# A change to a kernel

A Trainium2 kernel in raw Bass. Each change is traced through the code before it is run; then its result is given, and at the end why.

## The kernel

This version passes the check below. Parts that the changes do not touch are left out, as marked.

~~~python
from contextlib import ExitStack
import concourse.bass as bass
import numpy as np
from concourse import mybir
F32 = mybir.dt.float32
F32R = mybir.dt.float32r
BF16 = mybir.dt.bfloat16
I32 = mybir.dt.int32
U32 = mybir.dt.uint32
ALU = mybir.AluOpType
ACT = mybir.ActivationFunctionType
AX = mybir.AxisListType
P = 128
N_NODES = 1250
D = 1024
NT = -(-N_NODES // P)
NPAD = NT * P
LAST = N_NODES - (NT - 1) * P
KD = D // P
HALF = 512
# ... lines 21 to 24 left out
N_EDGES = 21250
ET = -(-N_EDGES // P)
RING = 8
# ... lines 28 to 34 stand in the diff
KH = HID // P
E1 = 8
TSLOTS = -(-((N_NODES + E1 * (P - 1)) // P) // 2) * 2
# ... lines 38 to 42 left out
MOEG = [(7, 3), (0, 4), (4, 3)]
MOE_POS = [0, 3, 7]
SUMROW = LAST
# ... lines 46 to 48 left out
SPLIT_Y = 2 * E0 * len(MOEG)
SPLIT_ROOT = SPLIT_Y + 2 * REL
SPLIT_GATE = SPLIT_ROOT + 2
SPLIT_TOP = SPLIT_GATE + 2
# ... lines 53 to 62 left out
A_UP = A_LIN + NT
A_Y = A_UP + E0 * KH * len(MOEG)
V_PRE = 0
V_DEC = 1
V_ROUTE = V_DEC + 2 * NT
V_DOWN = V_ROUTE + len(TOKG) + 1
V_ROOT = V_DOWN + E0 * 2 * NT
V_GATE0 = V_ROOT + 2 * NT
V_GATE = V_GATE0 + 2 * NT
V_ROUTE2 = V_GATE + 2 * NT
V_PRE2 = V_ROUTE2 + len(TOKG) + 1
# ... lines 74 to 83 stand in the diff
        def sb(name, shape, dt=F32):
            return ctx.enter_context(nc.sbuf_tensor(name, shape, dt))
        def sem(name):
            return ctx.enter_context(nc.semaphore(name))
# ... lines 88 to 90 left out
        y_dram = dram("y_rows", (NPAD, REL, D))
        inv_dram = dram("inv_count", (NPAD, REL))
        x3_dram = dram("x3_rows", (NPAD, D))
        gate0_dram = dram("gate0_rows", (NPAD, D))
        xn_dram = dram("xn_rows", (NPAD, D))
# ... lines 96 to 102 stand in the diff
            at[region] = base
            base += 4 * n
        sb("arena", [P, sum(size.values())])
        def place(name, region, shape, dt=F32, skip=0):
            return nc.alloc_sbuf_tensor_at(name, shape, dt, offset=at[region] + 4 * skip)
        X = place("X", "x", [P, NT, D])
        XT = place("XT", "xt", [P, KD, NPAD])
        U = place("U", "u", [P, NT * D])
# ... lines 111 to 117 stand in the diff
        xl = place("xl", "u", [P, KD, NPAD], F32R)
        wh = place("wh", "w", [P, 8, HALF], F32R)
        wl = place("wl", "w", [P, 8, HALF], F32R, skip=8 * HALF)
        raw = place("raw", "room", [P, 8, HALF])
        score_rows = place("score_rows", "xn", [8, NPAD])
        score_rows2 = place("score_rows2", "u", [8, NPAD])
        hh = place("hh", "xn", [P, KH, HALF], F32R)
        hl = place("hl", "os", [P, KH, HALF], F32R)
# ... lines 126 to 132 stand in the diff
        gate0_tile = place("gate0_tile", "w", [P, 2, D], skip=6 * D)
        u_rows = X
        hT = U[:, 0:KE * NPAD].rearrange("p (c n) -> p c n", c=KE)
# ... lines 136 to 148 left out
        e_key = scratch(ET)
        e_hot = scratch(NT * ET)
        e_cum = scratch(NT * ET)
        e_pos = scratch(ET)
        e_lane = scratch(ET)
        e_slot = scratch(ET)
# ... lines 155 to 157 left out
        e_pack = e_key
        perm_lane = room[:, :, 0:P]
        perm_val = room[:, :, P:P + 2 * SLOTS]
        iota_free = sb("iota_free", [P, SLOTS])
        iota_part = sb("iota_part", [P, 1])
# ... lines 163 to 169 stand in the diff
        l_w = sb("l_w", [P, SLOTS])
        l_src = sb("l_src", [P, SLOTS], I32)
        l_row8 = sb("l_row8", [P, SLOTS], I32)
        l_rel = sb("l_rel", [P, SLOTS])
        l_row = sb("l_row", [P, SLOTS])
        l_tile = sb("l_tile", [P, SLOTS], I32)
        l_inv_at = sb("l_inv_at", [P, SLOTS], I32)
        l_inv = sb("l_inv", [P, SLOTS])
        l_tmp = sb("l_tmp", [P, SLOTS])
# ... lines 179 to 185 stand in the diff
        prei = sb("prei", [P, 2, NT], I32)
        stats = sb("stats", [P, 2, 2, 6])
        mv = sb("mv", [P, NT, 2])
        std = sb("std", [P, NT])
        rstd = sb("rstd", [P, NT])
        b_enc = sb("b_enc", [P, KE])
# ... lines 192 to 198 stand in the diff
        b_route = sb("b_route", [P, E0])
        w_route2 = sb("w_route2", [P, KD, E1])
        b_route2 = sb("b_route2", [P, 2, E1])
        logits = sb("logits", [P, NT, 8])
        top = sb("top", [P, NT, 8])
# ... lines 204 to 222 left out
        b_rgcn = XN[:, 1, :]
        b_gate = XN[:, 0, :]
# ... lines 225 to 239 left out
        tok_raw2 = [place("tok_raw2_0", "xt", [P, KH, HALF], skip=16 * HALF), place("tok_raw2_1", "xn", [P, KH, HALF])]
        last_rows = [W[:].rearrange("p b (c n) -> p (b c) n", n=D)[:, m, :] for m in range(8)] + [XN[:, m, :] for m in range(NT - 8)]
        moe_rows = XT[:].rearrange("p k n -> p (k n)").rearrange("p (m n) -> p m n", m=NT)
        pairs = [ctx.enter_context(nc.psum_tensor(f"pair{i}", [P, D], F32)) for i in range(4)]
        banks = [pairs[i // 2][:, (i % 2) * HALF:(i % 2 + 1) * HALF] for i in range(8)]
# ... lines 245 to 250 stand in the diff
        def sems(n, *names):
            return [[sem(f"{x}{i}") for i in range(n)] for x in names]
        edges_in, consts_in, bias_in, pad_zero = map(sem, ("edges_in", "consts_in", "bias_in", "pad_zero"))
        (x_in,) = sems(3, "x_in")
        w_in, tok_rows_in, tok_bias_in = sems(2, "w_in", "tok_rows_in", "tok_bias_in")
# ... lines 256 to 261 stand in the diff
        room_zero = sem("room_zero")
        iota_done, consts_ready = sem("iota_done"), sem("consts_ready")
        stats_ready, std_ready, xn_ready = sem("stats_ready"), sem("std_ready"), sem("xn_ready")
        t_full, t_read = sem("t_full"), sem("t_read")
        a_full, a_read = sem("a_full"), sem("a_read")
        v_full, v_read = sem("v_full"), sem("v_read")
# ... lines 268 to 271 left out
        at_ready, issued = sem("at_ready"), sem("issued")
        hot1_ready = sem("hot1_ready")
        hot_ready, slot_added = sem("hot_ready"), sem("slot_added")
        slot_summed = sem("slot_summed")
        inv_ready, inv_stored = sem("inv_ready"), sem("inv_stored")
        inv_in, inv_kept, inv_listed = sem("inv_in"), sem("inv_kept"), sem("inv_listed")
# ... lines 278 to 286 left out
        csum_ready = sem("csum_ready")
        tok_high_ready = sem("tok_high_ready")
# ... lines 289 to 295 stand in the diff
        uh_ready = sem("uh_ready")
        (tiles_in,) = sems(2, "tiles_in")
# ... lines 298 to 305 left out
        def os_uses(k, n):
            return (n - k + 3) // 4
        @block.sync
        def _(sp):
            for dst, src in ((e_dst, a["dst"]), (e_src, a["src"]), (e_typ, a["edge_type_8"]), (e_w, a["edge_weight"])):
                sp.dma_start(dst, src.rearrange("(p t) -> p t", t=ET)).then_inc(edges_in, 16)
            tiles = a["x"][0:(NT - 1) * P, :].rearrange("(m p) d -> p m d", p=P)
            for i in range(2):
                lo, hi = (0, 4) if i == 0 else (4, NT - 1)
# ... lines 315 to 319 left out
            def wide(ap):
                return ap.rearrange("(k p) n -> p k n", p=P)
# ... lines 322 to 344 left out
            with sp.Fori(0, E0) as e:
                for g in range(len(MOEG)):
                    i = len(MOEG) * e + g
                    sp.wait_ge(wl_ready, 16 * i + 1)
                    src = a["L0_ffn_w1"][bass.ds(e, 1), :, :].rearrange("e (k p) n -> p (e k) n", p=P)
                    sp.dma_start(raw[:], src).then_inc(raw_in, 16)
                    sp.wait_ge(wl_ready, 16 * i + 9)
                    for h in range(2):
                        src = a["L0_ffn_w2"][bass.ds(e, 1), :, h * HALF:(h + 1) * HALF].rearrange("e (k p) n -> p (e k) n", p=P)
                        sp.dma_start(raw[:, h * KH:(h + 1) * KH, :], src).then_inc(raw_in, 16)
            def relation(r, h):
                src = a["L1_gnn_weight"][bass.ds(r, 1), :, h * HALF:(h + 1) * HALF]
                sp.dma_start(raw[:], src.rearrange("r (k p) n -> p (r k) n", p=P)).then_inc(raw_in, 16)
            sp.wait_ge(wl_ready, 8 * SPLIT_Y + 1)
            relation(0, 0)
            sp.wait_ge(stats_ready, 3)
            sp.dma_start(x3_dram.rearrange("(m p) d -> p m d", p=P), X[:]).then_inc(x3_stored, 16)
            sp.wait_ge(wl_ready, 8 * SPLIT_Y + 9)
            relation(0, 1)
            with sp.Fori(1, REL) as r:
                for h in range(2):
                    sp.wait_ge(wl_ready, 16 * r + (8 * SPLIT_Y + 8 * h + 1))
                    relation(r, h)
            sp.wait_ge(t_read, T_LN3 + 2 * NT)
            sp.dma_start(b_rgcn, a["L1_gnn_bias"].partition_broadcast(P)).then_inc(bias_in, 16)
            sp.dma_start(b_gate, a["L1_gnn_b_gate"].partition_broadcast(P)).then_inc(bias_in, 16)
# ... lines 371 to 385 stand in the diff
                sp.dma_start(x3_tile[:, m % 2, :], x3_dram[m * P:(m + 1) * P, :]).then_inc(tiles_in[m % 2], 16)
                sp.dma_start(gate0_tile[:, m % 2, :], gate0_dram[m * P:(m + 1) * P, :]).then_inc(tiles_in[m % 2], 16)
            def weights(new, loads, arrived):
                sp.sem_inc(sp_turn, 1)
                with sp.If(new != 0):
                    for dst, src in loads:
                        sp.dma_start(dst, src).then_inc(arrived, 16)
                with sp.Else():
                    sp.sem_inc(arrived, 16 * len(loads))
# ... lines 395 to 414 left out
        def _(pool):
# ... lines 416 to 430 left out
            pool.memset(room[:], 0.0).then_inc(room_zero, 1)
            pool.wait_ge(list_zero, 16)
            pool.wait_ge(scatter_ready, 1)
            for n, t in enumerate(range(ET - SCATTERED, ET)):
                if n:
# ... lines 436 to 455 stand in the diff
            for s in range(SLOTS):
                if s >= RING0:
                    pool.wait_ge(slot_summed, s + 1)
                pool.indirect_dma_start(rows_h2[:, s % RING0, :], None, h2_dram,
                                        bass.IndirectOffsetOnAxis(ap=l_src[:, s:s + 1], axis=0)
                                        ).then_inc(rows_in[s % RING0], 16)
            pool.wait_ge(inv_stored, 16)
            pool.wait_ge(a_full, A_Y + 1)
            inv_rows = inv_dram.rearrange("n (r o) -> (n r) o", o=1)
            with pool.Fori(0, SLOTS // RING) as i:
                pool.tensor_copy(at_ring[:, 0, :], l_inv_at[:, bass.ds(RING * i, RING)]).then_inc(at_ready, 1)
                pool.wait_ge(at_ready, i + 1)
                pool.sem_inc(issued, 1)
                for k in range(RING):
                    pool.indirect_dma_start(inv_ring[:, k:k + 1], None, inv_rows,
                                            bass.IndirectOffsetOnAxis(ap=at_ring[:, 0, k:k + 1], axis=0)
                                            ).then_inc(inv_in, 16)
                pool.wait_ge(inv_in, 16 * RING * (i + 1))
                pool.sem_inc(issued, 1)
                pool.tensor_copy(l_inv[:, bass.ds(RING * i, RING)], inv_ring[:, :]).then_inc(inv_kept, 1)
# ... lines 476 to 488 stand in the diff
                    pool.sem_inc(issued, 1)
                    pool.tensor_copy(at_ring[:, 0, b:b + 1], tok_list[:, bass.ds(2 * i + b, 1)]).then_inc(at_ready, 1)
                    pool.wait_ge(at_ready, rounds + 2 * i + b + 1)
                    pool.sem_inc(issued, 1)
# ... lines 493 to 496 left out
            for k in range(4):
                pool.wait_ge(os_out[k], 16 * os_uses(k, total))
# ... lines 499 to 503 left out
        def _(pe):
            mm = nc.tensor.matmul
# ... lines 506 to 517 left out
            def transpose_x(base):
                for m in range(NT):
                    pe.wait_ge(xn_ready, (base_ln[base]) * NT + m + 1)
                    row = last_rows[m] if base == T_LN4 else XN[:, m % 2, :]
# ... lines 522 to 609 left out
            def expert(e, sum_constants=False):
                for g, (m0, tiles) in enumerate(MOEG):
# ... lines 612 to 644 left out
                    if g == 0 and sum_constants:
                        pe.wait_ge(v_read, 2 * NT * e + V_DOWN + 2 * tiles)
                        for h in range(2):
                            cols = slice(h * HALF, (h + 1) * HALF)
# ... lines 649 to 656 left out
            def split_unit(u, bank, full, read, base):
                for m in range(NT):
                    cols = slice(m * P, (m + 1) * P)
                    pe.wait_ge(read, base + (m - 1))
                    for k in range(KD):
                        if m == 0:
                            pe.wait_ge(wl_ready, 8 * u + (k + 2))
                        o = bank[m % 2]
                        mm(o, xh[:, k, cols], wh[:, k, :], start=(k == 0), stop=False)
                        mm(o, xl[:, k, cols], wh[:, k, :], start=False, stop=False)
                        last = mm(o, xh[:, k, cols], wl[:, k, :], start=False, stop=(k == KD - 1))
                        if m == NT - 1 and k < KD - 1:
                            last.then_inc(w_free, 1)
                    last.then_inc(full, 1)
# ... lines 671 to 693 stand in the diff
                    transpose4(T_U + 2 * m + j, [u_rows[:, m, (4 * j + q) * P:(4 * j + q + 1) * P] for q in range(4)])
            transpose_u(0)
            for m in range(NT):
# ... lines 697 to 699 left out
                for h in range(2):
                    q = V_GATE + 2 * m + h
                    pe.wait_ge(v_read, q - 1)
                    for k in range(KD):
                        if m == 0:
                            pe.wait_ge(gate_l_ready, 8 * h + k + 1)
# ... lines 706 to 773 left out
        def _(act):
            def copy(dst, src, func=ACT.Copy, **kw):
                return nc.scalar.activation(dst, src, func, **kw)
# ... lines 777 to 854 left out
            def split_h(u, full, group):
                act.wait_ge(raw_in, 16 * u + (RAW_Y + 16))
                for k in range(KD):
                    if k < KD - 1:
                        act.wait_ge(w_free, 7 * u + (FREE_Y - 7 + k + 1))
                    else:
                        act.wait_ge(full, group)
                    piece_h(k)
            with act.Fori(0, REL) as r:
                for h in range(2):
                    for m in range(NT):
# ... lines 866 to 870 left out
                        act.wait_ge(os_out[k], 16 * (2 * NT // 4) * r + 16 * (n // 4))
                        act.wait_ge(a_full, 2 * NT * r + (A_Y + j + 1))
                        copy(OS[:, k, :], a_bank[(A_Y + j) % 2][:]).then_inc(a_read, 1)
# ... lines 874 to 894 stand in the diff
                    act.wait_ge(t_full, q + 1)
# ... lines 896 to 903 stand in the diff
            roots(4)
            for m in range(NT):
                act.wait_ge(xn_ready, 3 * NT + m + 1)
# ... lines 907 to 912 left out
            def take(n, parity, dst, func=ACT.Copy):
                act.wait_ge(t_full, n + (T_SLOT + 1))
                copy(dst, tok_bank[parity][:].rearrange("p (q n) -> p q n", q=4), func).then_inc(tok_high_ready, 1)
# ... lines 916 to 934 left out
            def tok_slot_step(i, b, final=False):
                s = 2 * i + b
                if not final:
                    at = slot_new[0:1, s + 1:s + 2] if isinstance(i, int) else slot_new[0:1, bass.ds(s + 1, 1)]
# ... lines 939 to 964 left out
        def _(dve):
            v = nc.vector
            steps = [0]
            def link(ins):
                steps[0] += 1
                ins.then_inc(dve_step, 1)
                dve.wait_ge(dve_step, steps[0])
# ... lines 972 to 984 left out
            def normalise(n, base, kept=False, split=False):
                dve.wait_ge(std_ready, n)
                link(v.reciprocal(rstd[:], std[:]))
                for m in range(NT):
                    if m >= 2 and not kept:
                        dve.wait_ge(t_full, base + 2 * m - 2)
                    row = last_rows[m] if kept else XN[:, m % 2, :]
                    v.tensor_scalar(row, X[:, m, :], mv[:, m, 0:1], rstd[:, m:m + 1],
                                    ALU.subtract, ALU.mult).then_inc(xn_ready, 1)
# ... lines 994 to 996 left out
                    x_low(NT - 1, base)
            def keep_scores(q, n, rows):
# ... lines 999 to 1005 stand in the diff
                link(last)
                link(v.tensor_tensor_scan(cum, onehot, onehot, 0.0, ALU.add, ALU.max))
                ends = cum.rearrange("p (g t) -> p g t", t=cols)[:, :, cols - 1]
                v.memset(pre[:, 2, 0:1], 0.0)
                v.tensor_copy(pre[:, 2, 1:groups], ends[:, 0:groups - 1])
                link(v.tensor_copy(pre[:, 0, gs], ends))
# ... lines 1012 to 1020 stand in the diff
                v.sem_inc(v_read, 1)
                link(v.scalar_tensor_tensor(pre[:, 3, gs], pre[:, 7, gs], 1.0, pre[:, 2, gs], ALU.subtract, ALU.subtract))
                for g in range(groups):
                    part = slice(g * cols, (g + 1) * cols)
                    last = v.scalar_tensor_tensor(onehot[:, part], cum[:, part], pre[:, 3, g:g + 1], onehot[:, part], ALU.add, ALU.mult)
                v.scalar_tensor_tensor(tmp, key, float(groups), far, ALU.is_ge, ALU.mult)
                link(last)
                link(v.tensor_reduce(pos, onehot.rearrange("p (g t) -> p t g", t=cols), AX.X, ALU.add))
                link(v.tensor_tensor(pos, pos, tmp, ALU.add))
# ... lines 1030 to 1044 left out
            v.tensor_scalar(pad_mask[:, 1:2], pad_mask[:, 0:1], -1.0, 1.0, ALU.mult, ALU.add).then_inc(consts_ready, 1)
# ... lines 1046 to 1050 left out
            def first_ln():
                for m in range(NT):
                    if m in (0, 4, NT - 1):
                        dve.wait_ge(x_in[(0, 4, NT - 1).index(m)], 16)
# ... lines 1055 to 1061 stand in the diff
            link(v.tensor_copy(e_lane, e_dst))
            link(v.tensor_scalar(e_dst, e_t0, 7, None, ALU.arith_shift_right))
            link(v.tensor_copy(e_slot, e_dst))
            link(v.scalar_tensor_tensor(e_pack, e_src, float(REL), e_typ, ALU.mult, ALU.add))
# ... lines 1066 to 1072 left out
            v.sem_inc(scatter_ready, 1)
            dve.wait_ge(list_zero, 16)
            def permute(t, k, first=False):
                if not first:
                    dve.wait_ge(perm_done, t - 3)
                col = (lambda ap: ap[:, t:t + 1]) if isinstance(t, int) else (lambda ap: ap[:, bass.ds(t, 1)])
# ... lines 1079 to 1098 left out
            def make_hots(lo):
                col = lambda ap: ap[:, lo:lo + BATCH]
                ks = slice(lo % RING, lo % RING + BATCH)
                def wide(ap, n):
                    return ap.unsqueeze(2).broadcast_to([P, BATCH, n])
# ... lines 1104 to 1106 left out
                v.tensor_tensor(hot1[:, ks, :], iota(P), wide(col(l_row), P), ALU.is_equal).then_inc(hot1_ready, 1)
            tile_regs = [dve.alloc_register(f"tile{k}") for k in range(BATCH)]
            def add_slots(lo):
                regs = [tile_regs[s % BATCH] for s in range(lo, lo + BATCH)]
                dve.reg_load(regs, l_tile[0:1, lo:lo + BATCH])
                tiles = [dve.snap(r, min_val=0, max_val=NT - 1) for r in regs]
                for s, t in zip(range(lo, lo + BATCH), tiles):
                    dve.wait_ge(slot_summed, RING0 + s + 1)
                    if s > 0:
# ... lines 1116 to 1124 stand in the diff
                make_hots(lo)
            v.memset(agg, 0.0).then_inc(agg_zero, 1)
            dve.wait_ge(agg_zero, 1)
            for lo in range(0, SLOTS, BATCH):
                if lo in LIN_AT:
                    m = LIN_AT.index(lo)
                    dve.wait_ge(slot_added, lo)
                    dve.wait_ge(a_full, A_LIN + m + 1)
                    v.tensor_tensor(agg[:, m, :], a_bank[(A_LIN + m) % 2][:], agg[:, m, :], ALU.add).then_inc(a_read, 1)
                    dve.wait_ge(a_read, A_LIN + m + 1)
# ... lines 1135 to 1137 left out
            dve.wait_ge(slot_added, SLOTS)
# ... lines 1139 to 1145 left out
            for m in range(NT):
                for h in range(2):
                    q = V_DEC + 2 * m + h
                    cols = slice(h * HALF, (h + 1) * HALF)
# ... lines 1150 to 1192 left out
            def expert(e, final=False):
# ... lines 1194 to 1201 left out
                for g, (m0, tiles) in enumerate(MOEG):
                    i = len(MOEG) * e + g
                    sum_group = m0 + tiles == NT
                    for c in range(KH):
# ... lines 1206 to 1210 left out
                        high = hh[:, c, 0:tiles * P]
                        dve.wait_ge(a_read, KH * i + (A_UP + c + 1))
                        if sum_group:
                            col = (NT - 1 - m0) * P + SUMROW
# ... lines 1215 to 1222 left out
                    for m in range(m0, m0 + tiles):
                        for h in range(2):
                            j = 2 * (MOE_POS[g] + m - m0) + h
                            cols = slice(h * HALF, (h + 1) * HALF)
# ... lines 1227 to 1239 left out
                    if final and g > 0:
                        dve.wait_ge(v_read, 2 * NT * e + V_DOWN + 2 * (MOE_POS[g] + tiles))
# ... lines 1242 to 1248 left out
            def split_l(u):
                for k in range(KD):
                    piece_l(u, k)
# ... lines 1252 to 1301 stand in the diff
                    u_low(m + 1)
                dve.wait_ge(tiles_in[b], 32 * (m // 2) + 32)
                link(v.tensor_scalar(xn_tile[:, b, :], x3_tile[:, b, :], mv[:, m, 0:1], rstd[:, m:m + 1], ALU.subtract, ALU.mult))
                dve.wait_ge(tanh_ready, m + 1)
                link(v.tensor_tensor(mixed[:, b, :], mixed[:, b, :], xn_tile[:, b, :], ALU.subtract))
                for h in range(2):
                    q = V_GATE + 2 * m + h
                    cols = slice(h * HALF, (h + 1) * HALF)
                    dve.wait_ge(v_full, q + 1)
                    v.tensor_tensor(gate0_tile[:, b, cols], gate0_tile[:, b, cols], v_bank[q % 2][:], ALU.add).then_inc(v_read, 1)
                dve.wait_ge(v_read, V_GATE + 2 * m + 2)
# ... lines 1313 to 1453 left out
~~~

## The check

Each version is built for the chip and then run in the instruction-level simulator with its race detector on. The run must end, and the outputs must be finite and agree with the reference within bounds. A version can fail by a data race, a semaphore race, a deadlock, NaN or inf, wrong values, a read of memory that it has not written, or a refusal by the build. The simulator fills memory that was never written with NaN and refuses most reads of bytes that still belong to an earlier tile. The race detector takes semaphore waits and drains, with what follows from them, as order. Queue order serves between TensorE's matmuls and transposes, except in the row-tile case below; on another engine it does not order a compute instruction's write after an earlier compute instruction's read, whatever the distance. It also counts as data races, when nothing orders them, two engines on one PSUM bank and 32-partition quadrant, reads included; two matmuls from different row tiles of one tiling mode into one bank and quadrant; and two Pool instructions in which different Q7 cores both read or both write the same 16 partitions, the cores being counted from each operand's start partition. A wait on an engine's compute instruction covers its earlier compute instructions. Most reads of SBUF or PSUM bytes last written under another tensor's name are refused, padding included.

## Change 1, to the kernel above

~~~diff
--- before.py
+++ after.py
@@ -28,7 +28,12 @@
 RING0 = 16
 BATCH = 4
 SCATTERED = 47
-SLOTS = -(-((N_EDGES + NT * (P - 1)) // P) // RING) * RING
+PAIRS = (N_EDGES + NT * (2 * P - 1)) // (2 * P)
+SLOTS = 2 * PAIRS
+RING1 = 5
+CHANGE, END = 8, 16
+UNIT_SLOTS = 4 * (NT - 1) + CHANGE
+assert SLOTS % RING == 0 and 4 * UNIT_SLOTS + END - CHANGE == SLOTS
 REL = 8
 E0 = 4
 HID = 512
@@ -74,10 +79,13 @@
 V_LIST2 = V_PRE2 + 1
 V_SLOT = V_LIST2 + 1
 O_Y = NT
-O_GATE0 = O_Y + 2 * NT * REL
-O_MOE = O_GATE0 + 2 * NT
+O_MOE = O_Y + 2 * NT * REL
 RAW_Y = 16 * 3 * E0 * len(MOEG)
 FREE_Y = 13 * E0 * len(MOEG)
+def halved(s):
+    return s % 6 != 5
+def halved_before(s):
+    return s - s // 6
 def build(nc, a, out):
     ctx = ExitStack()
     with ctx:
@@ -96,7 +104,7 @@
         moe_dram = dram("moe_rows", (TSLOTS * P, D))
         list_rows = (P - 1) * SLOTS + (int(NOWHERE) >> 7) + ET
         list_dram = dram("list_rows", (list_rows + 1, 2))
-        size = dict(x=NT * D, xt=NT * D, u=NT * D, w=8 * D, room=4 * D, xn=2 * D, os=4 * HALF)
+        size = dict(x=NT * D, xt=NT * D, u=NT * D, w=8 * D, room=4 * D, xn=2 * D, os=4 * HALF, b2=D, hot=RING * P, sel=P)
         base = -(-nc.sbuf_base // 32) * 32
         at = {}
         for region, n in size.items():
@@ -111,7 +119,6 @@
         W = place("W", "w", [P, 2, 8 * HALF])
         room = place("room", "room", [P, 4, D])
         rows_h2 = XT[:].rearrange("p k n -> p (k n)")[:, 0:RING0 * EMBP].rearrange("p (b n) -> p b n", n=EMBP)
-        rows_y = W[:].rearrange("p b (c n) -> p (b c) n", n=D)
         XN = place("XN", "xn", [P, 2, D])
         OS = place("OS", "os", [P, 4, HALF])
         xh = place("xh", "xt", [P, KD, NPAD], F32R)
@@ -126,7 +133,14 @@
         h_raw = place("h_raw", "os", [P, KH, HALF])
         gate_h = [place(f"gate_h{h}", r, [P, 8, HALF], F32R) for h, r in enumerate(("xt", "u"))]
         gate_l = [place(f"gate_l{h}", r, [P, 8, HALF], F32R, skip=8 * HALF) for h, r in enumerate(("xt", "u"))]
-        raw1 = [place(f"raw1_{h}", r, [P, 4, HALF], skip=16 * HALF) for h, r in enumerate(("xt", "u"))]
+        gate_raw = [place(f"gate_raw{h}", r, [P, 8, HALF], skip=8 * HALF) for h, r in enumerate(("xt", "u"))]
+        unit_raw = place("unit_raw", "w", [P, 8, HALF], skip=8 * HALF)
+        y_at = [("room", i * D) for i in range(4)] + [("xn", D)]
+        rows_y = [place(f"rows_y{i}", r, [P, D], skip=n) for i, (r, n) in enumerate(y_at)]
+        low_y = [place(f"low_y{i}", r, [P, D], F32R, skip=n) for i, (r, n) in enumerate(y_at)]
+        high_y = [place("high_y0", "b2", [P, D], F32R), place("high_y1", "os", [P, D], F32R, skip=2 * HALF)]
+        hot01 = place("hot01", "hot", [P, RING, P], F32R)
+        hot_inv = place("hot_inv", "sel", [P, P])
         uh = place("uh", "w", [P, 2, KD, P], F32R)
         ul = place("ul", "w", [P, 2, KD, P], F32R, skip=2 * D)
         x3_tile = place("x3_tile", "w", [P, 2, D], skip=4 * D)
@@ -163,7 +177,7 @@
         ident = sb("ident", [P, P])
         before = sb("before", [P, P])
         ones = sb("ones", [P, P])
-        sel_sum = sb("sel_sum", [P, P])
+        sel_sum = place("sel_sum", "sel", [P, P])
         pad_mask = sb("pad_mask", [P, 3])
         eps = sb("eps", [P, 1])
         l_pack = sb("l_pack", [P, SLOTS], I32)
@@ -179,7 +193,7 @@
         at_ring = sb("at_ring", [P, 2, RING], I32)
         inv_ring = sb("inv_ring", [P, RING])
         hot = XN[:, 0, :].rearrange("p (c n) -> p c n", n=P)
-        hot1 = sb("hot1", [P, RING, P], BF16)
+        hot1 = place("hot1", "hot", [P, RING, P], BF16)
         hotr = sb("hotr", [P, RING, REL], BF16)
         count = sb("count", [P, NT, REL])
         pre = sb("pre", [P, 8, NT])
@@ -192,7 +206,7 @@
         b_up = sb("b_up", [P, E0 * KH])
         g_up = sb("g_up", [P, E0 * KH])
         g_up2 = sb("g_up2", [P, E0 * KH])
-        b2_rows = sb("b2_rows", [E0, D])
+        b2_rows = place("b2_rows", "b2", [E0, D])
         w_route = sb("w_route", [P, KD, E0])
         route_h = sb("route_h", [P, KD, E0], F32R)
         route_l = sb("route_l", [P, KD, E0], F32R)
@@ -245,6 +259,7 @@
         a_bank, v_bank, t_bank = banks[0:2], banks[2:4], banks[4:6]
         sum_bank = [banks[2], banks[3], banks[6], banks[7]]
         list_bank = banks[6]
+        sum_pair = [pairs[0], pairs[2], pairs[3]]
         perm_iota = banks[7][:, 0:SLOTS]
         sum_iota = banks[4][:, 0:P]
         tok_bank = banks[4:7]
@@ -256,6 +271,12 @@
         xn_stored = sem("xn_stored")
         (os_out,) = sems(4, "os_out")
         (rows_in,) = sems(RING0, "rows_in")
+        (y_in,) = sems(RING1, "y_in")
+        (gate0_out,) = sems(2, "gate0_out")
+        (unit_in,) = sems(2, "unit_in")
+        (gate_in,) = sems(4, "gate_in")
+        u_init = sem("u_init")
+        high_ready, low_ready, hot_inv_ready = sem("high_ready"), sem("low_ready"), sem("hot_inv_ready")
         agg_zero = sem("agg_zero")
         list_zero, scatter_ready, scattered, list_in = map(sem, ("list_zero", "scatter_ready", "scattered", "list_in"))
         (moe_in,) = sems(NT, "moe_in")
@@ -289,7 +310,7 @@
         x3_stored = sem("x3_stored")
         route_parts_ready = sem("route_parts_ready")
         xh_ready = sem("xh_ready")
-        raw_in, raw1_in = sem("raw_in"), sem("raw1_in")
+        raw_in = sem("raw_in")
         w_free = sem("w_free")
         wh_ready, wl_ready = sem("wh_ready"), sem("wl_ready")
         gate_h_ready, gate_l_ready = sem("gate_h_ready"), sem("gate_l_ready")
@@ -371,15 +392,33 @@
             root = [a["L1_gnn_root"][:, h * HALF:(h + 1) * HALF] for h in range(2)]
             bottom = [a["L1_gnn_w_gate"][D:2 * D, h * HALF:(h + 1) * HALF] for h in range(2)]
             top = [a["L1_gnn_w_gate"][0:D, h * HALF:(h + 1) * HALF] for h in range(2)]
-            for u, src in zip(range(SPLIT_ROOT, SPLIT_TOP + 1), root + bottom + top):
-                sp.wait_ge(wl_ready, 8 * u + 1)
-                sp.dma_start(raw[:], wide(src)).then_inc(raw_in, 16)
+            sp.wait_ge(wl_ready, 8 * SPLIT_ROOT + 1)
+            sp.dma_start(raw[:], wide(root[0])).then_inc(raw_in, 16)
+            def next_unit(j, src):
+                sp.wait_ge(w_free, FREE_Y + 7 * (2 * REL + j) - 3)
+                sp.dma_start(unit_raw[:, 0:4, :], wide(src[0:4 * P, :])).then_inc(unit_in[0], 16)
+                sp.wait_ge(v_full, V_ROOT + j * NT)
+                sp.dma_start(unit_raw[:, 4:8, :], wide(src[4 * P:8 * P, :])).then_inc(unit_in[1], 16)
+            def gate0_out_tile(n):
+                h, m = divmod(n, NT)
+                sp.wait_ge(v_read, V_GATE0 + n + 1)
+                sp.dma_start(gate0_dram[m * P:(m + 1) * P, h * HALF:(h + 1) * HALF], OS[:, n % 2, :]).then_inc(gate0_out[n % 2], 16)
+            next_unit(1, root[1])
+            next_unit(2, bottom[0])
+            for n in range(NT - 2):
+                gate0_out_tile(n)
+            next_unit(3, bottom[1])
+            for n in range(NT - 2, 2 * NT - 2):
+                gate0_out_tile(n)
             sp.wait_ge(v_full, V_GATE)
-            for j in range(2):
-                sp.dma_start(raw1[j][:], wide(top[1][4 * j * P:4 * (j + 1) * P, :])).then_inc(raw1_in, 16)
-            sp.wait_ge(slot_summed, RING0 + 2 * SLOTS)
-            for k in range(4):
-                sp.wait_ge(os_out[k], 16 * os_uses(k, O_MOE))
+            for h in range(2):
+                for j in range(2):
+                    rows = slice(4 * j * P, 4 * (j + 1) * P)
+                    sp.dma_start(gate_raw[h][:, 4 * j:4 * j + 4, :], wide(top[h][rows, :])).then_inc(gate_in[2 * h + j], 16)
+            for n in range(2 * NT - 2, 2 * NT):
+                gate0_out_tile(n)
+            for k in range(2):
+                sp.wait_ge(gate0_out[k], 16 * NT)
             for m in range(NT):
                 if m >= 2:
                     sp.wait_ge(mixed_ready, m - 1)
@@ -436,20 +475,6 @@
                     pool.wait_ge(perm_done, n * (PERMUTED - 8) // SCATTERED)
                 pool.indirect_dma_start(list_dram, bass.IndirectOffsetOnAxis(ap=e_at[:, t:t + 1], axis=0),
                                         e_rec[:, t, :], None).then_inc(scattered, 16)
-            def gather_slots(table, at_list, rows, done, rounds_done):
-                with pool.Fori(0, SLOTS // (2 * RING)) as i:
-                    for half in range(2):
-                        pool.tensor_copy(at_ring[:, half, :], at_list[:, bass.ds(2 * RING * i + half * RING, RING)]).then_inc(at_ready, 1)
-                        for k in range(RING):
-                            if k % BATCH == 0:
-                                pool.wait_ge(slot_summed, done + 2 * RING * i + half * RING + k + BATCH + RING0 - RING)
-                                pool.sem_inc(issued, 1)
-                            if k == 0:
-                                pool.wait_ge(at_ready, rounds_done + 2 * i + half + 1)
-                                pool.sem_inc(issued, 1)
-                            pool.indirect_dma_start(rows(k), None, table,
-                                                    bass.IndirectOffsetOnAxis(ap=at_ring[:, half, k:k + 1], axis=0)
-                                                    ).then_inc(rows_in[k], 16)
             pool.wait_ge(list_ready, 1)
             for k in range(4):
                 pool.wait_ge(os_out[k], 16 * os_uses(k, NT))
@@ -476,13 +501,25 @@
                 pool.wait_ge(inv_kept, i + 1)
                 pool.sem_inc(issued, 1)
             pool.sem_inc(inv_listed, 1)
+            pool.wait_ge(x3_stored, 16)
+            pool.wait_ge(xn_ready, 3 * NT)
+            pool.wait_ge(bias_in, 48)
+            for m in range(NT):
+                pool.tensor_copy(u_rows[:, m, :], b_rgcn).then_inc(u_init, 1)
+            pool.wait_ge(u_init, NT)
+            pool.wait_ge(wl_ready, 8 * SPLIT_ROOT + 9)
             for k in range(4):
-                pool.wait_ge(os_out[k], 16 * os_uses(k, O_GATE0))
-            pool.wait_ge(v_full, V_GATE)
-            gather_slots(y_dram.rearrange("n r d -> (n r) d"), l_row8, lambda k: rows_y[:, k, :], SLOTS, SLOTS // RING)
+                pool.wait_ge(os_out[k], 16 * os_uses(k, O_MOE))
+            y_rows = y_dram.rearrange("n r d -> (n r) d")
+            for s in range(SLOTS):
+                if s >= RING1:
+                    pool.wait_ge(slot_summed, RING0 + SLOTS + s - RING1 + 1)
+                pool.indirect_dma_start(rows_y[s % RING1][:], None, y_rows,
+                                        bass.IndirectOffsetOnAxis(ap=l_row8[:, s:s + 1], axis=0)
+                                        ).then_inc(y_in[s % RING1], 16)
             pool.wait_ge(tok_list_ready, 1)
             pool.wait_ge(xn_stored, 16 * NT)
-            rounds = 2 * SLOTS // RING
+            rounds = SLOTS // RING
             with pool.Fori(0, TSLOTS // 2) as i:
                 for b in range(2):
                     pool.wait_ge(t_full, T_SLOT + 3 * (2 * i + b) - 4)
@@ -671,23 +708,49 @@
             with pe.Fori(0, REL) as r:
                 for h in range(2):
                     split_unit(2 * r + (SPLIT_Y + h), [a_bank[(A_Y + j) % 2] for j in range(2)], a_full, a_read, 2 * NT * r + (A_Y + h * NT))
+            def sum_slot(s):
+                p = s // 2
+                if s % 2 == 0 and p >= 3:
+                    pe.wait_ge(slot_added, SLOTS + p - 2)
+                o = sum_pair[p % 3]
+                first, last = s % 2 == 0, s % 2 == 1
+                if halved(s):
+                    pe.wait_ge(hot1_ready, SLOTS // BATCH + s // BATCH + 1)
+                    pe.wait_ge(low_ready, halved_before(s) + 1)
+                    hot_s, high, low = hot01[:, s % RING, :], high_y[halved_before(s) % 2], low_y[s % RING1]
+                    for h in range(2):
+                        cols = slice(h * HALF, (h + 1) * HALF)
+                        mm(o[:, cols], hot_s, high[:, cols], start=first, stop=False)
+                    for h in range(2):
+                        cols = slice(h * HALF, (h + 1) * HALF)
+                        done = mm(o[:, cols], hot_s, low[:, cols], start=False, stop=last)
+                else:
+                    pe.wait_ge(hot_inv_ready, s // 6 + 1)
+                    pe.wait_ge(y_in[s % RING1], 16 * (s // RING1 + 1))
+                    for h in range(2):
+                        cols = slice(h * HALF, (h + 1) * HALF)
+                        done = mm(o[:, cols], hot_inv[:], rows_y[s % RING1][:, cols], start=first, stop=last)
+                done.then_inc(slot_summed, 1)
+            pe.wait_ge(a_read, A_Y + 2 * NT * REL)
             for j in range(4):
-                split_unit(SPLIT_ROOT + j, [v_bank[(V_ROOT + i) % 2] for i in range(2)], v_full, v_read, V_ROOT + j * NT)
-            pe.wait_ge(v_read, V_GATE)
-            def slot_sum2(i, k, first=False):
-                done = SLOTS + RING * i + k
-                if not first or k >= 4:
-                    pe.wait_ge(slot_added, done - 3)
-                pe.wait_ge(hot_ready, done + 1)
-                pe.wait_ge(rows_in[k], 16 * i + 16 * (SLOTS // RING0) + 16)
-                pair = pairs[(k + 1) % 4]
-                mm(pair[:, 0:HALF], hot[:, k, :], rows_y[:, k, 0:HALF], start=True, stop=True)
-                mm(pair[:, HALF:D], hot[:, k, :], rows_y[:, k, HALF:D], start=True, stop=True).then_inc(slot_summed, 1)
-            for k in range(RING):
-                slot_sum2(0, k, first=True)
-            with pe.Fori(1, SLOTS // RING) as i:
-                for k in range(RING):
-                    slot_sum2(i, k)
+                for m in range(NT):
+                    cols = slice(m * P, (m + 1) * P)
+                    o = v_bank[(V_ROOT + j * NT + m) % 2]
+                    pe.wait_ge(v_read, V_ROOT + j * NT + m - 1)
+                    for k in range(KD):
+                        if m == 0:
+                            pe.wait_ge(wl_ready, 8 * (SPLIT_ROOT + j) + (k + 2))
+                        mm(o, xh[:, k, cols], wh[:, k, :], start=(k == 0), stop=False)
+                        mm(o, xl[:, k, cols], wh[:, k, :], start=False, stop=False)
+                        last = mm(o, xh[:, k, cols], wl[:, k, :], start=False, stop=(k == KD - 1))
+                        if k == KD - 1:
+                            last.then_inc(v_full, 1)
+                        elif m == NT - 1:
+                            last.then_inc(w_free, 1)
+                        if m > 0 and k % 2 == 1:
+                            sum_slot(UNIT_SLOTS * j + 4 * (m - 1) + k // 2)
+                for s in range(CHANGE if j < 3 else END):
+                    sum_slot(UNIT_SLOTS * j + 4 * (NT - 1) + s)
             pe.wait_ge(agg_ready, 2)
             def transpose_u(m):
                 for j in range(2):
@@ -874,21 +937,27 @@
                         act.wait_ge(a_read, 2 * NT * r + (A_Y + j + 1))
                         act.dma_start(y_dram[m * P:(m + 1) * P, bass.ds(r, 1), h * HALF:(h + 1) * HALF],
                                       OS[:, k:k + 1, :]).then_inc(os_out[k], 16)
-            for j in range(4):
-                for m in range(NT):
-                    if m == NT - 1 and j < 3:
-                        split_h(SPLIT_ROOT - SPLIT_Y + j + 1, v_full, V_ROOT + (j + 1) * NT)
-                    if j >= 2:
-                        act.wait_ge(v_read, V_ROOT + j * NT + m + 1)
-                        k = (O_GATE0 + (j - 2) * NT + m) % 4
-                        act.dma_start(gate0_dram[m * P:(m + 1) * P, (j - 2) * HALF:(j - 1) * HALF], OS[:, k, :]).then_inc(os_out[k], 16)
-            act.wait_ge(v_full, V_GATE)
-            act.wait_ge(raw_in, RAW_Y + 16 * (SPLIT_TOP - SPLIT_Y + 1))
-            for k in range(KD):
-                copy(gate_h[0][:, k, :], raw[:, k, :]).then_inc(gate_h_ready, 1)
-            act.wait_ge(raw1_in, 32)
-            for k in range(KD):
-                copy(gate_h[1][:, k, :], raw1[k // 4][:, k % 4, :]).then_inc(gate_h_ready, 1)
+            act.wait_ge(inv_listed, 1)
+            for s in range(SLOTS):
+                if halved(s):
+                    n = halved_before(s)
+                    act.wait_ge(y_in[s % RING1], 16 * (s // RING1 + 1))
+                    if n >= 2:
+                        before_s = next(t for t in range(s - 1, -1, -1) if halved(t) and halved_before(t) == n - 2)
+                        act.wait_ge(slot_summed, RING0 + SLOTS + before_s + 1)
+                    copy(high_y[n % 2][:], rows_y[s % RING1][:], scale=l_inv[:, s:s + 1]).then_inc(high_ready, 1)
+                j, at = divmod(s + 1, UNIT_SLOTS)
+                if at == 0 and j < 4:
+                    for k in range(KD):
+                        if k % 4 == 0:
+                            act.wait_ge(unit_in[k // 4], 16 * j)
+                        copy(wh[:, k, :], unit_raw[:, k, :]).then_inc(wh_ready, 1)
+                if s in (SLOTS - 6, SLOTS - 1):
+                    h = (0, 1)[s == SLOTS - 1]
+                    for k in range(KD):
+                        if k % 4 == 0:
+                            act.wait_ge(gate_in[2 * h + k // 4], 16)
+                        copy(gate_h[h][:, k, :], gate_raw[h][:, k, :]).then_inc(gate_h_ready, 1)
             for m in range(NT):
                 for j in range(2):
                     q = T_U + 2 * m + j
@@ -896,8 +965,6 @@
                     if m >= 2:
                         act.wait_ge(v_full, V_GATE + 2 * m - 2)
                     copy(uh[:, m % 2, 4 * j:4 * j + 4, :], t_bank[q % 2][:].rearrange("p (q n) -> p q n", q=4)).then_inc(uh_ready, 1)
-                if m == 0:
-                    act.wait_ge(gate_l_ready, KD)
                 if m >= 2:
                     act.wait_ge(mixed_ready, m - 1)
                 nc.scalar.activation(mixed[:, m % 2, :], u_rows[:, m, :], ACT.Tanh).then_inc(tanh_ready, 1)
@@ -999,7 +1066,7 @@
                 for g, (lo, cnt) in enumerate(TOKG):
                     dve.wait_ge(v_full, q + g + 1)
                     v.tensor_copy(rows[0:n, lo:lo + cnt], v_bank[(q + g) % 2][0:n, 0:cnt]).then_inc(v_read, 1)
-            def sort(key, groups, cols, onehot, cum, pos, bank, full, tmp, far, between=lambda: None):
+            def sort(key, groups, cols, onehot, cum, pos, bank, full, tmp, far, between=lambda: None, rows=P):
                 gs = slice(0, groups)
                 for g in range(groups):
                     last = v.tensor_scalar(onehot[:, g * cols:(g + 1) * cols], key, float(g), None, ALU.is_equal)
@@ -1012,9 +1079,9 @@
                 v.tensor_tensor(pre[:, 1, gs], pre[:, 0, gs], pre[:, 2, gs], ALU.subtract).then_inc(counts_ready, 1)
                 between()
                 dve.wait_ge(v_full, full + 1)
-                link(v.tensor_scalar(prei[:, 0, gs], bank[:, 16:16 + groups], float(P - 1), None, ALU.add))
-                link(v.tensor_scalar(prei[:, 1, gs], prei[:, 0, gs], 7, None, ALU.arith_shift_right))
-                link(v.tensor_copy(pre[:, 4, gs], prei[:, 1, gs]))
+                link(v.tensor_scalar(prei[:, 0, gs], bank[:, 16:16 + groups], float(rows - 1), None, ALU.add))
+                link(v.tensor_scalar(prei[:, 1, gs], prei[:, 0, gs], rows.bit_length() - 1, None, ALU.arith_shift_right))
+                link(v.tensor_scalar(pre[:, 4, gs], prei[:, 1, gs], float(rows // P), None, ALU.mult))
                 link(v.tensor_tensor_scan(pre[:, 5, gs], pre[:, 4, gs], pre[:, 4, gs], 0.0, ALU.add, ALU.max))
                 link(v.tensor_tensor(pre[:, 6, gs], pre[:, 5, gs], pre[:, 4, gs], ALU.subtract))
                 link(v.scalar_tensor_tensor(pre[:, 7, gs], pre[:, 6, gs], float(P), bank[:, 0:groups], ALU.mult, ALU.add))
@@ -1055,7 +1122,7 @@
                     last = ln_stats(m)
                 last.then_inc(stats_ready, 1)
                 normalise(1, T_LN1)
-            sort(e_key, NT, ET, e_hot, e_cum, e_pos, v_bank[0], V_PRE, e_lane, e_slot, first_ln)
+            sort(e_key, NT, ET, e_hot, e_cum, e_pos, v_bank[0], V_PRE, e_lane, e_slot, first_ln, 2 * P)
             slot_groups(l_tile[:], l_tmp[:], SLOTS, NT)
             link(v.tensor_copy(e_t0, e_pos))
             link(v.tensor_scalar(e_dst, e_t0, P - 1, None, ALU.bitwise_and))
@@ -1116,9 +1183,6 @@
                         dve.wait_ge(slot_added, s)
                     v.tensor_tensor(agg[:, bass.ds(t, 1), :], sum_bank[s % 4][:].rearrange("p (o n) -> p o n", o=1),
                                     agg[:, bass.ds(t, 1), :], ALU.add).then_inc(slot_added, 1)
-            def make_hot(i, k):
-                col = (lambda ap: ap[:, RING * i + k:RING * i + k + 1]) if isinstance(i, int) else (lambda ap: ap[:, bass.ds(RING * i + k, 1)])
-                v.tensor_scalar(hot[:, k, :], iota_free[:, 0:P], col(l_row), col(l_inv), ALU.is_equal, ALU.mult).then_inc(hot_ready, 1)
             dve.wait_ge(t_read, T_LN1 + 2 * NT)
             link(v.tensor_copy(sum_iota, iota_free[:, 0:P]))
             for lo in range(0, RING, BATCH):
@@ -1252,50 +1316,95 @@
             with dve.Fori(0, REL) as r:
                 for h in range(2):
                     split_l(2 * r + (SPLIT_Y + h + 1))
+            pair_regs = [dve.alloc_register(f"pair_tile{k}") for k in range(BATCH)]
+            def pair_tiles(lo):
+                dve.reg_load(pair_regs, l_tile[0:1, lo:lo + BATCH])
+                return [dve.snap(r, min_val=0, max_val=NT - 1) for r in pair_regs[0::2]]
+            def serve(s):
+                if s % BATCH == 0:
+                    if s >= RING:
+                        dve.wait_ge(slot_summed, RING0 + SLOTS + s - BATCH)
+                    ks = slice(s % RING, s % RING + BATCH)
+                    row = l_row[:, s:s + BATCH].unsqueeze(2).broadcast_to([P, BATCH, P])
+                    at = iota_free[:, 0:P].unsqueeze(1).broadcast_to([P, BATCH, P])
+                    v.tensor_tensor(hot01[:, ks, :], at, row, ALU.is_equal).then_inc(hot1_ready, 1)
+                if halved(s):
+                    n = halved_before(s)
+                    dve.wait_ge(high_ready, n + 1)
+                    v.scalar_tensor_tensor(low_y[s % RING1][:], rows_y[s % RING1][:], l_inv[:, s:s + 1],
+                                           high_y[n % 2][:].bitcast(F32), ALU.mult, ALU.subtract).then_inc(low_ready, 1)
+                else:
+                    if s >= 6:
+                        dve.wait_ge(slot_summed, RING0 + SLOTS + s - 5)
+                    v.tensor_scalar(hot_inv[:], iota_free[:, 0:P], l_row[:, s:s + 1], l_inv[:, s:s + 1],
+                                    ALU.is_equal, ALU.mult).then_inc(hot_inv_ready, 1)
+            def add_pair(p, tile, evicted):
+                dve.wait_ge(slot_summed, RING0 + SLOTS + 2 * p + 2)
+                dve.wait_ge(slot_added, SLOTS + p)
+                dve.wait_ge(v_read, V_ROOT + evicted)
+                v.tensor_tensor(u_rows[:, bass.ds(tile, 1), :], sum_pair[p % 3][:].rearrange("p (o n) -> p o n", o=1),
+                                u_rows[:, bass.ds(tile, 1), :], ALU.add).then_inc(slot_added, 1)
+            def evict(q, added):
+                j, m = divmod(q, NT)
+                o = v_bank[(V_ROOT + q) % 2]
+                cols = slice((j % 2) * HALF, (j % 2 + 1) * HALF)
+                dve.wait_ge(v_full, V_ROOT + q + 1)
+                if j < 2:
+                    dve.wait_ge(slot_added, SLOTS + added)
+                    v.tensor_tensor(u_rows[:, m, cols], o[:], u_rows[:, m, cols], ALU.add).then_inc(v_read, 1)
+                else:
+                    n = q - 2 * NT
+                    if n >= 2:
+                        dve.wait_ge(gate0_out[n % 2], 16 * (n // 2))
+                    v.tensor_tensor(OS[:, n % 2, :], o[:], b_gate[:, cols], ALU.add).then_inc(v_read, 1)
+            AHEAD = 3
+            tiles = {}
+            def step(s, evicted):
+                if s % BATCH == 2:
+                    tiles[0], tiles[1] = pair_tiles(s - 2)
+                if s % 2 == 0 and s > 0:
+                    add_pair((s - 2) // 2, tiles[((s - 2) // 2) % 2], min(evicted, 2 * NT))
+                if s + AHEAD < SLOTS:
+                    serve(s + AHEAD)
             dve.wait_ge(bias_in, 48)
-            dve.wait_ge(x3_stored, 16)
+            for k in range(2):
+                dve.wait_ge(os_out[k], 16 * os_uses(k, O_MOE))
+            dve.wait_ge(inv_listed, 1)
+            dve.wait_ge(u_init, NT)
+            for s in range(AHEAD):
+                serve(s)
             for j in range(4):
                 for m in range(NT):
-                    if m == NT - 1 and j < 3:
-                        split_l(SPLIT_ROOT + j + 1)
-                    q = V_ROOT + j * NT + m
-                    cols = slice((j % 2) * HALF, (j % 2 + 1) * HALF)
-                    if j < 2:
-                        dve.wait_ge(v_full, q + 1)
-                        v.tensor_tensor(u_rows[:, m, cols], v_bank[q % 2][:], b_rgcn[:, cols], ALU.add).then_inc(v_read, 1)
-                    else:
-                        n = O_GATE0 + (j - 2) * NT + m
-                        dve.wait_ge(os_out[n % 4], 16 * (n // 4))
-                        dve.wait_ge(v_full, q + 1)
-                        v.tensor_tensor(OS[:, n % 4, :], v_bank[q % 2][:], b_gate[:, cols], ALU.add).then_inc(v_read, 1)
-            dve.wait_ge(inv_listed, 1)
-            dve.wait_ge(v_read, V_GATE)
-            for k in range(RING):
-                make_hot(0, k)
-            def add_slot2(i, k, first=False):
-                t = dve.value_load(l_tile[0:1, k:k + 1] if first else l_tile[0:1, bass.ds(RING * i + k, 1)], min_val=0, max_val=NT - 1)
-                dve.wait_ge(slot_summed, RING * i + (SLOTS + RING0 + k + 1))
-                dve.wait_ge(slot_added, RING * i + (SLOTS + k))
-                v.tensor_tensor(u_rows[:, bass.ds(t, 1), :], pairs[(k + 1) % 4][:].rearrange("p (o n) -> p o n", o=1),
-                                u_rows[:, bass.ds(t, 1), :], ALU.add).then_inc(slot_added, 1)
-            with dve.Fori(0, SLOTS // RING - 1) as i:
-                for k in range(RING):
-                    add_slot2(i, k)
-                    make_hot(i + 1, k)
-            for k in range(RING):
-                add_slot2(SLOTS // RING - 1, k)
-            dve.wait_ge(slot_added, 2 * SLOTS)
+                    if m == 0 and j > 0:
+                        for k in range(KD):
+                            dve.wait_ge(wh_ready, 8 * (SPLIT_ROOT + j) + (k + 1))
+                            v.tensor_tensor(wl[:, k, :], unit_raw[:, k, :], wh[:, k, :].bitcast(F32), ALU.subtract).then_inc(wl_ready, 1)
+                    for i in range(4 if m > 0 else 0):
+                        s = UNIT_SLOTS * j + 4 * (m - 1) + i
+                        step(s, j * NT + m - (i < 2))
+                        if i == 1:
+                            evict(j * NT + m - 1, s // 2)
+                for i in range(CHANGE if j < 3 else END):
+                    s = UNIT_SLOTS * j + 4 * (NT - 1) + i
+                    step(s, (j + 1) * NT - (i < 2))
+                    if i == 1:
+                        evict((j + 1) * NT - 1, s // 2)
+            add_pair(PAIRS - 1, tiles[1], 2 * NT)
+            dve.wait_ge(slot_added, SLOTS + PAIRS)
             v.sem_inc(agg_ready, 1)
-            for k in range(2 * KD):
+            def gate_low(k):
                 dve.wait_ge(gate_h_ready, k + 1)
                 h, k8 = divmod(k, KD)
-                src = raw[:, k8, :] if h == 0 else raw1[k8 // 4][:, k8 % 4, :]
-                v.tensor_tensor(gate_l[h][:, k8, :], src, gate_h[h][:, k8, :].bitcast(F32), ALU.subtract).then_inc(gate_l_ready, 1)
+                v.tensor_tensor(gate_l[h][:, k8, :], gate_raw[h][:, k8, :], gate_h[h][:, k8, :].bitcast(F32), ALU.subtract).then_inc(gate_l_ready, 1)
             def u_low(m):
                 for j in range(2):
                     part = (slice(None), m % 2, slice(4 * j, 4 * j + 4), slice(None))
                     second_part(ul[part], uh[part], T_U + 2 * m + j, (uh_ready, 2 * m + j + 1))
+            for k in range(4):
+                gate_low(k)
             u_low(0)
+            for k in range(4, 2 * KD):
+                gate_low(k)
             for m in range(NT):
                 b = m % 2
                 if m + 1 < NT:
~~~

### Trace

1. Hunks in order.
 - Constants: SLOTS=2*PAIRS, RING1=5, CHANGE/END, UNIT_SLOTS; O_GATE0 dropped; halved helpers.
 - Placement: regions b2, hot, sel added; rows_y, low_y, high_y, hot01, hot_inv, gate_raw, unit_raw placed; hot1, sel_sum, b2_rows moved into regions.
 - PSUM: sum_pair = pairs 0, 2, 3. Semaphores y_in, gate0_out, unit_in, gate_in, u_init, high_ready, low_ready, hot_inv_ready.
 - SP: root, bottom and top loads; gate0 stores.
 - Pool: u_rows filled with b_rgcn, new gather loop, rounds.
 - PE: units interleaved with slot sums. ACT: high parts, wh copies, gate_h. DVE: sort by 256 rows, serve/add_pair/evict, gate_low.

2. Constants. NT=10, and 21250+10*255=23800; 23800//256=92, so PAIRS=92 and SLOTS=184. 184%8=0 if RING is 8. UNIT_SLOTS=36+8=44; 4*44+16-8=184. The assert holds. Old SLOTS: 21250+1270=22520, //128=175, rounded to 176. BATCH 4 divides 184. The first gather uses RING0=16, and 184 is not a multiple of 16. Its loop is `for s in range(SLOTS)` with `rows_in[s % RING0]`, a static loop. The removed gather was the one that needed 2*RING.

3. Does `slot_summed` start the second phase at RING0+SLOTS? The first-phase add waits `RING0 + s + 1`, and the old second phase waited `SLOTS+RING0+k+1`. Pool uses RING0+SLOTS+s-RING1+1, which means slot s-5 is summed. This agrees.

4. Sort with rows=256: prei=(count+255)>>8 since bit_length(256)-1=8. pre4=prei*2 is the tile count in 128-row slots. For rows=128 the multiplier is 1. Each group starts on an even slot, so both slots of a pair share a tile. `pair_regs[0::2]` takes slots lo and lo+2, the tiles of pairs lo/2 and lo/2+1. Trailing slots past the last group take a tile from slot_groups, clamped as before, with zero weight.

5. Space. Added regions: b2 D=4096 bytes, hot 8*128*4=4096, sel 512. Removed: b2_rows 4096, hot1 2048, sel_sum 512. Growth is 2048 bytes plus about 8 columns on each list. raw1 is gone as a placement only. The total cannot be formed from the printed lines.

6. Region overlaps. rows_y0..3 lie in room at 0..3 D, and rows_y4 at XN+D, which is b_rgcn (XN[:,1,:]). b_gate is XN[:,0,:]. Pool copies b_rgcn into u_rows and waits u_init NT before the gathers, so slot 4 overwrites b_rgcn after its last read. b_gate stays for evict. high_y0 is b2; high_y1 is os at 2*HALF, OS slots 2 and 3; the gate0 output uses OS slots 0 and 1. The room region is raw, whose last raw reader is split_l for unit SPLIT_ROOT (8*SPLIT_ROOT+8 increments).

7. wl_ready 8*SPLIT_ROOT+9: is the offset 1? The SP waits use 8*u+1 before loading unit u, so 8u+1 means units below u are done. 8*SPLIT_ROOT+9 therefore means unit SPLIT_ROOT is done. PE waits 8*u+k+2 for piece k of u, which fits. The last pre-loop split_l is `2*7+1+1` above SPLIT_Y = SPLIT_ROOT. Its wl increments reach 8*SPLIT_ROOT+9, and Pool's wait is met. raw is then free for rows_y.

8. Does wh for SPLIT_ROOT get made in ACT's y loop? split_h there has u argument 2r+h+1, up to 16, so that is the root unit. It waits `raw_in 16*u+RAW_Y+16`, and SP's root[0] load supplies it. Good.

9. unit_raw is w at skip 8*HALF: the same bytes as wl. W is 8*D = 16*HALF floats, wh takes 0..8*HALF and wl 8*HALF..16*HALF. next_unit(1) writes unit_raw[0:4] after w_free ≥ FREE_Y+7*(16+1)-3. Each unit gives 7 frees (k=0..6). Are the units before it counted fully? SPLIT_Y units 0..15 give 7 each, and unit SPLIT_ROOT gives 7 more, 17*7. Minus 3 means k=0..3 of the root unit's m=9 are done, so wl k 0..3 are free. The second half waits v_full V_ROOT+j*NT: j=1 is all 10 groups of root[0]. Good. In v_full terms, V_ROOT counts earlier groups, so this closes.

10. ACT copies wh after slot s with s+1=44j'. At s=43, divmod gives j=1, at=0, so unit 1. Waits unit_in[0] and [1] at 16. Writing wh k needs PE to have finished wh of unit 0; unit_in[1] was issued after v_full all ten, but unit_in[0] only after k=3 is done. ACT writes wh[0..3] after unit_in[0], when PE has read k=0..3 in m=9. Then wh[4..7] after unit_in[1]. Good.

11. DVE makes wl[k] from unit_raw[k] in place, names wl and unit_raw over the same bytes, at unit start. It waits wh_ready 8*(SPLIT_ROOT+j)+(k+1). Does wh_ready have an offset of 1? `piece_l` is left out, and wh_ready counts are 8 per unit, with wl_ready offset 1 visible from the first wait 16*i+1. The wl offset comes from an initial increment; DVE wh waits of 8u+k+1 are natural for no offset. DVE reads unit_raw after wh_ready, which follows unit_in, so the load is in order through ACT. The unit's 8 wl increments go 8u+2..8u+9. PE waits match.

12. Does the order of ACT and DVE deadlock around unit changes? ACT after copy of slot 43 does wh. DVE step(s) serves s+3. Step 43 serves slot 46, which waits high_ready of halved 46, whose ACT copy comes after wh for unit 1. ACT needs unit_in[1], after v_full of unit 0's last group. PE unit 0: the m=9 pass ends with sum slot 35. Then tail slots 36..43. Slot 35 needs served 35, i.e. DVE step 32. DVE steps up to 32 need: step 32, add_pair 15 (slots to 31), and evicts. So v_full of unit 0 arrives early. DVE step 41 (i=5 of the tail) serves 44: high 44 waits ACT after wh, which needs unit_in[1], v_full 10 only. SP next_unit(1) is not blocked by others. Fine. DVE step 37 (i=1) evicts m=9. Good.

13. Unit 2: next_unit(2) after next_unit(1): waits w_free 7*18-3, v_full V_ROOT+20. Then gate0_out_tile(0..7), waiting v_read V_GATE0+n+1, with V_GATE0=V_ROOT+2NT. next_unit(3) then waits w_free 7*19-3, which is in m=9 of unit 2. Group m=9 of unit 2 waits v_read V_ROOT+20+8, i.e. n=0..7 evicted. Evict n=7 waits gate0_out[1] ≥48: stores n=1,3,5. SP order supplies these. Evict n=8 needs gate0_out[0] at 64 (n=0,2,4,6), and n=9 needs n=7. Stores n=8.. come after next_unit(3), whose second wait is v_full V_ROOT+30. Evict n=10 belongs to unit 3 and needs store n=8, issued after next_unit(3). Good. SP then stores n=8..17, waits v_full V_GATE, loads gate_raw, then n=18,19. Group 39 (m=9, n=19) is full after PE waits v_read n=17. Evict n=18 needs n=16 stored, and it is. Good.

14. gate_raw overlaps. gate_raw[0] is xt at 8*HALF..16*HALF, gate_h[0] is xt 0..8*HALF. XT and xl are free after unit 3, which is v_full V_GATE. gate_h ACT h=0 after slot SLOTS-6=178, waiting gate_in. PE's m=9 of unit 3 ends before slot 132+36=168; fine. Later gate_in needs nothing from slots. gate_l[0] is written over gate_raw[0], in place. Good.

15. u_rows is X, stored by x3_stored; Pool waits x3_stored, xn_ready 3*NT. Another X reader: LN3 normalisation reads X on DVE, covered by xn_ready. Stats are earlier on DVE. b_rgcn is in XN[:,1], arriving by bias_in 48 after t_read T_LN3+2NT. Good. Do PE transposes read XN at room? No.

16. Pool's tensor_copy into u_rows, then DVE waits u_init NT. Good. Evict j<2 adds into u_rows[:,m,cols], with slot_added SLOTS+added, added=s//2, s=step index at i==1. At m=1: s=1, added 0. At s=5: step(4) issued add_pair(1), so two pairs are issued, and added=2. Good. After evict, add_pair waits v_read evicted: step(s, jNT+m-(i<2)). Step 4 has m=2, i=0: evicted=1; evict(0) was done at s=1. Step 2: m=1,i=2: evicted 1. Good. Capped at 2NT, since later evictions do not touch u_rows.

17. Back-to-back evictions into different half tiles write disjoint bytes. OS slots 0,1 before the first evict: DVE waits os_out[0..1]. high_y1 on OS 2,3: ACT writes it after y_in, which follows Pool's os_out waits for all k. Good. high_y0 on b2: b2_rows is read by PE in the experts. DVE? Pool's wait wl_ready 8*SPLIT_ROOT+9 comes from DVE long after, and PE's expert matmuls precede the y-unit matmuls whose w_free that split waited on. Good.

18. hot01 aliases hot1. First DVE write of hot01: first-phase PE reads of hot1 ended by slot_summed, which DVE add waits covered (slot_added SLOTS). hot1_ready counts: first phase one per batch, 46; second 46+s//4+1. Good. hot_inv on sel: sel_sum's PE reads are in experts, ended.

19. DVE serve(s) at s≥8, s%4==0 waits slot_summed base+s-4: slots to s-5, freeing ring positions s-8..s-5. It is issued at step s-3. PE reaching s-5 needs serves to s-5 and add_pair for pair p-3: s-5 is in pair about s/2-3, needing pair s/2-6. Fine. hot_inv for s: slots 5, 11; wait base+s-5 means slot s-6 summed. Issued at step s-3. PE slot s-6 precedes. Fine.

20. low_y aliases rows_y, written in place by DVE under another name; PE reads low_y for halved slots, and rows_y for unhalved ones. y_in gathers write rows_y afterwards; Pool waits slot_summed s-4. ACT reads rows_y before DVE's write through high_ready. Unhalved slot 5 reads rows_y0 freshly gathered. PE operands there are F32 on both sides, and the halved ones F32R on both sides; both go to one accumulation group in fp32. high_ready for n≥2 waits the slot of n-2; PE needs ACT n-2 only. Good.

21. PSUM. sum_pair[0]=pair0 = banks 0,1 = a_bank; PE waits a_read A_Y+160. Pairs 2 and 3 = banks 4..7; v_bank=2,3. t_bank 4,5 last readers are LN3's T reads, covered by PE's earlier `t_read` waits. For t reuse at transpose_u: agg_ready 2 follows slot_added SLOTS+PAIRS. Interleaved groups are in separate banks. Bank conflict of PE writing pair p%3 while DVE reads p-3: PE waits slot_added SLOTS+p-2, meaning pairs 0..p-3 are added. Good. Two start matmuls per pair hit two banks. Good.

22. Order in PE: slot s in k%2==1 at m≥1: indices 4(m-1)+k//2. At m=1,k=1: slot 0 requires serve(0), made beforehand. DVE evict(0) at s=1 comes after step(1). PE group m=2 waits v_read V_ROOT+1, evict(0); before it slots 0..3 need serves 3 (step 0). Slot 3 in m=1 k=7. Served 4 at step 1. Good. Group m=3 waits evict(1), at s=5; step 4 waits add_pair(1), i.e. slots 2,3 summed, in m=1. Good. At j=1 start: PE m=0 waits v_read V_ROOT+9: evict(8) at s=33. m=1 needs evict(9) at s=37. wl pieces follow DVE step 43, which adds pair 20 at step 42 (slots 40,41) and serve(46). Serve(46) needs gathered slot 46: slot 41 summed. PE tail slots 36..43 run before unit 1. Serve(44) waits slots to 39. Serve(47) is unhalved and issued at step 44, after the wl block. Good: no cycle.

23. A hazard: serve for slot 46 reads high_y; ACT high for slot 46 needs n-2 summed. Slot 46's n=46-7=39; n=37 is slot 44? halved_before(44)=37. So ACT for slot 46 waits for slot 44 to be summed. Slot 44 is summed only in unit 1 at m=1, k=1. PE there needs wl_ready for unit 1, issued by DVE after step 43. Step 43 runs serve(43+3=46), which waits high_ready 40, ACT's slot 46. ACT waits slot_summed of slot 44; PE waits for wl of unit 1; DVE is stuck before the wl block. Is 44 right? before_s for n=39 is the halved t with halved_before(t)=37: t=44, 44-7=37, and 44%6=2, halved. 45: 38; 46: 39. The slot indices in unit 1: m=1,i=0 is UNIT_SLOTS*1+0=44.

24. Could the last tail slots of unit 0 include 44? `for s in range(CHANGE)` gives 44*0+36+0..7 = 36..43. No. Does DVE reach step 43 before the wl block? `for i in range(CHANGE)`: s=36..43, step(43) with s+AHEAD=46<184 calls serve(46). 46%6=4, so it is halved, and `dve.wait_ge(high_ready, n + 1)` is 40. ACT gives the 40th only in its slot 46 turn, after `act.wait_ge(slot_summed, RING0 + SLOTS + 45)`. The count reaches RING0+SLOTS+44 after slot 43. The wl block is at `m == 0 and j > 0`, after this. PE at m=0 k=0 of unit 1 waits wl_ready 8*(SPLIT_ROOT+1)+2; unit SPLIT_ROOT's last increment made it 8*SPLIT_ROOT+9. No other producer of unit 1's low parts is shown. The wait cycle closes.

25. Forecast. Placement, PSUM pairs, sort and SP ordering hold. ACT, PE and DVE wait on each other at slot 46 on every schedule, since each instruction stream is in program order. Nothing earlier fails. The expected first failure is a deadlock.

Verdict before the run: it deadlocks (chance of passing: 4 in 100).

### Result

The version deadlocked.

~~~text
DeadlockException: Deadlock detected!
simulate(): machine quiescent with 50 timeline(s) still parked — deadlock:
  core 0 I-10944: parked on SemWait { wait: SyncWait { sync_type: semaphore, id: 188, ant_name: Some("slot_summed"), wait_mode: sem_ge_imm, wait_value: Some(245), wait_reg: None }, receive_overhead_ns: 8 }
  core 0 I-16622: parked on SemWait { wait: SyncWait { sync_type: semaphore, id: 148, ant_name: Some("high_ready"), wait_mode: sem_ge_imm, wait_value: Some(40), wait_reg: None }, receive_overhead_ns: 7 }
  core 0 I-1684: parked on SemWait { wait: SyncWait { sync_type: semaphore, id: 188, ant_name: Some("slot_summed"), wait_mode: sem_ge_imm, wait_value: Some(245), wait_reg: None }, receive_overhead_ns: 8 }
[cut]
~~~

## Trying a fix

Steps 23 and 24 found this cycle. `high_ready` 40 is DVE in `serve(46)`; `slot_summed` 245 = 16+184+45 is ACT's wait for slot 44 and Pool's for gather 49. The PE wait is cut. Unit 3 repeats it: slot 134 needs slot 132. The low parts must precede each unit's last tail step.

~~~diff
--- before.py
+++ after.py
@@ -1376,8 +1376,4 @@
             for j in range(4):
                 for m in range(NT):
-                    if m == 0 and j > 0:
-                        for k in range(KD):
-                            dve.wait_ge(wh_ready, 8 * (SPLIT_ROOT + j) + (k + 1))
-                            v.tensor_tensor(wl[:, k, :], unit_raw[:, k, :], wh[:, k, :].bitcast(F32), ALU.subtract).then_inc(wl_ready, 1)
                     for i in range(4 if m > 0 else 0):
                         s = UNIT_SLOTS * j + 4 * (m - 1) + i
@@ -1387,4 +1383,8 @@
                 for i in range(CHANGE if j < 3 else END):
                     s = UNIT_SLOTS * j + 4 * (NT - 1) + i
+                    if j < 3 and i == CHANGE - 1:
+                        for k in range(KD):
+                            dve.wait_ge(wh_ready, 8 * (SPLIT_ROOT + j + 1) + (k + 1))
+                            v.tensor_tensor(wl[:, k, :], unit_raw[:, k, :], wh[:, k, :].bitcast(F32), ALU.subtract).then_inc(wl_ready, 1)
                     step(s, (j + 1) * NT - (i < 2))
                     if i == 1:
~~~

With the block before step 43, its `wh_ready` waits need only ACT's turn 43 and `unit_in`; slot 43 was served at step 40 and slot 44 at step 41. PE can then enter unit 1, sum slot 44 and release slot 46. The same holds at 132; at 88 nothing is lost. Counts and space stay. The risk is a fault after slot 44 that the deadlock hid, in the left-out tail, in the space shared under several names or in the F32 and F32R sums. Chance of passing: 77 in 100.

The patched version passed the check.

The pass confirms that the cycle is gone with the low parts ahead of `step(43)` and `step(131)`; the patched version was not run on a chip. The patch cures the fault. It gives up serving slots 46, 90 and 134 ahead of those parts. "must precede each unit's last tail step" is too wide: slot 90 waits only for slot 87, a slot of unit 1, and unit 3 has no next unit.

## Why change 1 failed

The deciding rule comes from the code: each stream runs in program order, and an increment that stands behind another wait cannot come before that wait is met.

Before the change no slot sum of this phase stood between two units. DVE made the next unit's low parts with `split_l` at `m == NT - 1`, and PE began the sums only after `pe.wait_ge(v_read, V_GATE)`. A chip would hang as well: the Trainium skill on debugging hangs names unsatisfiable semaphore waits as a cause.

The trace in hindsight. The forecast was right, and steps 23 and 24 decided it.

Step 12 is false where it closes the unit change as "Fine": it stopped at slot 44 and never followed slot 46 to ACT's wait. Step 20 is false in "PE needs ACT n-2 only": to sum the slot of n - 2, here slot 44, PE must first pass the `wl_ready` waits of unit 1's m = 0 group. Step 22 is false in "Good: no cycle": `serve(46)` also needs `high_ready` 40, not only a gathered row.

Step 11 rested on the left-out `piece_l`. Steps 17 and 18 rested on left-out PE readers of `b2_rows` and `sel_sum`, and step 21 on left-out readers of the transpose banks. The run of the patched version met no fault there.

To carry over. When a look-ahead step is placed before the work that opens the next unit, take each slot served by then, the furthest included, and follow every producer's buffer-reuse wait, checking that none needs a slot that is summed only in the next unit.
